# A change to a kernel

A Trainium2 kernel in raw Bass. Each change is traced through the code before it is run; then its result is given, and at the end why.

## The inputs

The reference program's inputs, by name, type and shape:

~~~text
x: float32 [4, 512, 512]
fside_BxS2xS2_0: float32 [4, 512, 512]
ctx_1024: float32 [4, 512, 256]
L0_ffn_gate_w: float32 [8, 512]
L0_ffn_w1: float32 [8, 512, 2048]
L0_ffn_b1: float32 [8, 2048]
L0_ffn_w2: float32 [8, 2048, 512]
L0_ffn_b2: float32 [8, 512]
~~~

## The kernel

This version passes the check below. Parts that the changes do not touch are left out, as marked.

~~~python
from contextlib import ExitStack
import concourse.bass as bass
from concourse import mybir
ALU = mybir.AluOpType
ACT = mybir.ActivationFunctionType
F32 = mybir.dt.float32
F32R = mybir.dt.float32r
BF16 = mybir.dt.bfloat16
U32 = mybir.dt.uint32
AX = mybir.AxisListType
ds = bass.ds
P = 128
# ... lines 13 to 28 left out
):
    B, T, D = x.shape
    O = gate_up.shape[1]
    I = ctx_w.shape[2]
    E, _, DFF = w1.shape
    TOPK = 2
    TT = T // P
    KD = D // P
    KI = I // P
# ... lines 38 to 53 stand in the diff
            return stack.enter_context(nc.sbuf_tensor(name, shape, dt))
        def sem(name):
            return ctx.enter_context(nc.semaphore(name))
        def each(name):
            return [sem(f"{name}{b}") for b in range(B)]
        slot = [ctx.enter_context(nc.psum_tensor(f"slot{i}", [P, 2, 512], F32)) for i in range(4)]
# ... lines 60 to 70 stand in the diff
        SLOTS = [uses.split() for uses in SLOT_USES]
        ALL_DRAINED = [len(uses) for uses in SLOTS]
        def place(use):
            for i, uses in enumerate(SLOTS):
# ... lines 75 to 82 stand in the diff
        neg_half = sb("neg_half", [P, 4])
        half = sb("half", [P, 4])
        euler = sb("euler", [P, TOPK * NT])
        gwt_hi = sb("gwt_hi", [P, KD, E], F32R)
        gwt_lo = sb("gwt_lo", [P, KD, E], F32R)
# ... lines 88 to 95 left out
        lk = sb("lk", [P, TOPK, NT])
        lmax = sb("lmax", [P, NT])
        lsub = sb("lsub", [P, TOPK, NT])
        lexp = sb("lexp", [P, TOPK, NT])
# ... lines 100 to 116 stand in the diff
        var_e = [batch_sb(f"var_e{c}_", [P, TT]) for c in (1, 2)]
        rstd = [batch_sb(f"rstd{c}_", [P, TT]) for c in (1, 2)]
        nmean = [batch_sb(f"nmean{c}_", [P, TT]) for c in (1, 2)]
        nmr = [batch_sb(f"nmr{c}_", [P, TT]) for c in (1, 2)]
        peak = [batch_sb("peak_x", [P, 2, KD]), batch_sb("peak_a", [P, 2, KI])]
        clip = batch_sb("clip", [P, 2, KD])
        crec = batch_sb("crec", [P, KD])
        ratio = batch_sb("ratio", [P, KD])
        sroot = batch_sb("sroot", [P, KD])
        smooth = batch_sb("smooth", [P, 2, KD])
# ... lines 127 to 149 stand in the diff
        filled = [sem(f"filled{i}") for i in range(4)]
        drained = [sem(f"drained{i}") for i in range(4)]
        dve_link = sem("dve_link")
        pool_link = sem("pool_link")
        gwt_ps, gwt_ready = sem("gwt_ps"), sem("gwt_ready")
        var_ready, rstd_ready, nmr_ready = each("var_ready"), each("rstd_ready"), each("nmr_ready")
        xn_ready, xn2_ready = each("xn_ready"), each("xn2_ready")
        ratio_ready, root_ready, smooth_ready = each("ratio_ready"), each("root_ready"), each("smooth_ready")
        srow_ready, wmul_ready = each("srow_ready"), each("wmul_ready")
# ... lines 159 to 178 stand in the diff
            sp.dma_start(gw_rows, gate_w).then_inc(gw_load, 16)
            def load_x(b):
                sp.dma_start(res[:, b * TT:(b + 1) * TT, :], x_v[b]).then_inc(x_load[b], 16)
            def load_w(b):
                sp.dma_start(wv[b][:, :, :], wt_v[b]).then_inc(w_load[b], 16)
# ... lines 184 to 191 left out
            for b in range(B):
                sp.dma_start(cv[b][:, :, :], cx_v[b]).then_inc(c_load[b], 16)
            sp.wait_ge(top_ready, 1)
# ... lines 195 to 228 stand in the diff
            for j in range(TT):
                sp.wait_ge(y_free, before + (B - 1) * TT + j + 1)
                sp.dma_start(out_v[B - 1, :, j, :], res[:, (B - 1) * TT + j, :]).then_inc(stored, 16)
            sp.wait_ge(stored, 16 * (B - 1 + TT))
        @block.gpsimd
        def _(pool):
            g = nc.gpsimd
            g.memset(ident[:, :], 0.0).then_inc(pool_link, 1)
# ... lines 237 to 321 left out
            add_residual(2, 1)
            add_residual(3, 0)
# ... lines 324 to 332 stand in the diff
            pe.wait_ge(consts_ready, 1)
            pe.wait_ge(gw_load, 16)
            for k in range(KD):
                last = t.transpose(bank[7][:, k * E:(k + 1) * E], gw_rows[:, k * P:(k + 1) * P], ident[0:E, 0:E])
            last.then_inc(gwt_ps, 1)
            pe.wait_ge(gwt_ready, 1)
            def fill(use):
# ... lines 340 to 345 stand in the diff
                pe.wait_ge(drained[i], n + 1)
            def raw_weight(b, h):
                pe.wait_ge(w_load[b], 16)
                ps, full = fill(f"w.{b}.{h}")
                for k in range(H):
                    for j in range(OT):
                        at = (H * h + k) * P
                        last = t.transpose(ps[:, k, j * P:(j + 1) * P], wv[b][:, j, at:at + P], ident[:, :])
                last.then_inc(full, 1)
            def raw_context(b):
                pe.wait_ge(c_load[b], 16)
                ps, full = fill(f"c.{b}")
                for k in range(KI):
                    for j in range(OT):
                        last = t.transpose(ps[:, k, j * P:(j + 1) * P], cv[b][:, j, k * P:(k + 1) * P], ident[:, :])
                last.then_inc(full, 1)
            def normed(b, h):
# ... lines 363 to 368 left out
                last.then_inc(full, 1)
# ... lines 370 to 402 left out
            def product(b, c, h):
# ... lines 404 to 408 left out
                for j in range(H):
                    at = (H * h + j) * P
                    for k in range(n):
                        last = t.matmul(ps[:, j, :], xq[b][:, k, at:at + P], wq[b][:, k, :],
                                        start=(k == 0), stop=(k == n - 1))
                last.then_inc(full, 1)
            def gated(b):
                ps, full = fill(f"a.{b}")
                for j in range(TT):
                    pe.wait_ge(a_ready[b], j + 1)
                    for k in range(KI):
                        last = t.transpose(ps[:, k, j * P:(j + 1) * P], xv[b][:, j, k * P:(k + 1) * P], ident[:, :])
                last.then_inc(full, 1)
            def normed2(b, h):
                ps, full = fill(f"y.{b}.{h}")
                for j in range(TT):
                    pe.wait_ge(xn2_ready[b], j + 1)
                    for k in range(H):
                        at = (H * h + k) * P
# ... lines 428 to 442 stand in the diff
                ps, full = fill("e")
                t.matmul(ps[:, 0, 0:E], logit_sum[:, 0:1].to_broadcast([E, P]), ident[0:E, 0:E],
                         start=True, stop=True).then_inc(full, 1)
            def logit_columns():
                for i in range(4):
                    pe.wait_ge(drained[i], ALL_DRAINED[i])
                for n in range(NT):
                    last = t.transpose(bank[3][:, n * E:(n + 1) * E],
                                       wsc_row[n // TT][0:E, n % TT * P:(n % TT + 1) * P], ident[0:E, 0:E])
                last.then_inc(logcol_ps, 1)
# ... lines 453 to 541 left out
            normed2(3, 1)
            router(2)
# ... lines 544 to 595 stand in the diff
            def normalise(b, c):
                act.wait_ge(nmr_ready[b], c)
# ... lines 598 to 600 left out
            sums = [0]
            def summed(ins):
                sums[0] += 1
                ins.then_inc(mom_link, 1)
                act.wait_ge(mom_link, sums[0])
            def moments(b, c):
                act.wait_ge(x_load[b], 16)
                for j in range(TT):
                    ins = s.activation(xv[b][:, j, :], res[:, b * TT + j, :], ACT.Identity,
# ... lines 610 to 618 left out
            def drain(use):
                i, n = place(use)
                act.wait_ge(filled[i], n + 1)
                return slot[i], drained[i]
            def keep_smooth_row(b, c):
                n = D if c == 1 else I
                ps, _ = drain(f"r{c}.{b}")
                s.copy(rows[b][:, 0:n], ps[:, 1, 0:n]).then_inc(srow_ready[b], 1)
            def round_x(b, c):
                n = D if c == 1 else I
                act.wait_ge(xscale_ready[b], c)
                for j in range(TT):
                    v = xv[b][:, j, 0:n]
                    s.activation(v, v, ACT.Copy, bias=ROUND, scale=rscale[b][:, 0, j:j + 1]).then_inc(xr_ready[b], 1)
            def integers_x(b, c, h):
                act.wait_ge(wmul_ready[b], OT * c)
                ps, empty = drain(f"xq{c}.{b}.{h}" if c == 1 else f"xq2.{b}")
                s.activation(xq[b][:, H * h:H * h + H, :], ps[:, :, :], ACT.Copy, bias=-ROUND).then_inc(empty, 1)
            def integers_w(b, c, h):
                ps, empty = drain(f"wq{c}.{b}.{h}" if c == 1 else f"wq2.{b}")
                s.activation(wq[b][:, H * h:H * h + H, :], ps[:, :, :], ACT.Copy, bias=-ROUND).then_inc(empty, 1)
            def keep_scale_row(b, c):
                ps, empty = drain(f"s{c}.{b}")
                s.copy(wsc_row[b][:, :], ps[:, 0, :]).then_inc(empty, 1)
            def gate(b, h):
                i, n = place(f"p1.{b}.{h}")
                act.wait_ge(drained[i], n + 1)
                for j in range(H * h, H * h + H):
# ... lines 647 to 662 stand in the diff
            moments(1, 1)
            normalise(0, 1)
# ... lines 665 to 713 left out
            integers_x(1, 2, 0)
            gate(3, 1)
            keep_smooth_row(2, 2)
# ... lines 717 to 723 stand in the diff
            keep_scale_row(2, 2)
            keep_logits(0)
            round_x(3, 2)
            keep_scale_row(3, 2)
            integers_x(3, 2, 0)
            integers_w(3, 2, 0)
# ... lines 730 to 772 stand in the diff
            chain = [0]
            def link(ins):
                chain[0] += 1
                ins.then_inc(dve_link, 1)
                dve.wait_ge(dve_link, chain[0])
# ... lines 778 to 780 left out
            v.tensor_tensor(gwt_lo[:, :, :], g_ps, gwt_hi[:, :, :].bitcast(F32), ALU.subtract).then_inc(gwt_ready, 1)
            def drain(use):
                i, n = place(use)
                dve.wait_ge(filled[i], n + 1)
                return slot[i], drained[i]
            def emptied(use):
                i, n = place(use)
                dve.wait_ge(drained[i], n + 1)
# ... lines 789 to 837 left out
            def smooth_x(b, c):
                n = D if c == 1 else I
                dve.wait_ge(srow_ready[b], c)
                ps, empty = drain(f"r{c}.{b}")
                row = ps[:, 0:1, 0:n].to_broadcast([P, TT, n])
                m = xv[b][:, :, 0:n]
                v.tensor_tensor(m, m, row, ALU.mult).then_inc(empty, 1)
# ... lines 845 to 849 left out
            def dequant(b, c, h):
                emptied(f"s{c}.{b}")
                ps, empty = drain(f"p{c}.{b}.{h}")
                dst = xv[b] if c == 1 else wv[b]
                for j in range(H):
                    ins = v.scalar_tensor_tensor(out=dst[:, H * h + j, :], in0=ps[:, j, :],
                                                 scalar=scale[b][:, 0, H * h + j:H * h + j + 1], in1=wsc_row[b][:, :],
                                                 op0=ALU.mult, op1=ALU.mult)
                ins.then_inc(empty, 1)
# ... lines 859 to 867 stand in the diff
                v.tensor_reduce(logit_sum[:, :], logit_part[:, :], AX.X, ALU.add).then_inc(sum_ready, 1)
                ps, empty = drain("e")
                v.tensor_copy(sum_row[:, :], ps[:, 0, 0:E]).then_inc(empty, 1)
# ... lines 871 to 873 left out
            def pick_logits():
# ... lines 875 to 880 left out
                for k in range(TOPK):
                    link(v.tensor_tensor(picked[:, :, :], cols,
                                         onehot[:, k:k + 1, :].to_broadcast([P, NT, E]), ALU.mult))
                    link(v.tensor_reduce(lk[:, k, :], picked[:, :, :], AX.X, ALU.add))
# ... lines 885 to 897 stand in the diff
            amax_w(1, 0)
            amax_w(1, 1)
# ... lines 900 to 971 left out
            keep_lo(2, 0)
            keep_lo(2, 1)
# ... lines 974 to 1030 stand in the diff
def kernel(**inputs):
    import numpy as np
# ... lines 1033 to 1036 left out
    for name in _INS:
        a = np.ascontiguousarray(inputs[name])
        arrays[f"in_{name}"] = a
        args.append(nc.dram_tensor(f"in_{name}", a.shape, mybir.dt.from_np(a.dtype), kind="ExternalInput").ap())
    args.append(nc.dram_tensor("out_x", _OUT, F32, kind="ExternalOutput").ap())
# ... lines 1042 to 1044 left out
~~~

## The check

Each version is built for the chip and then run in the instruction-level simulator with its race detector on. The run must end, and the outputs must be finite and agree with the reference within bounds. A version can fail by a data race, a semaphore race, a deadlock, NaN or inf, wrong values, a read of memory that it has not written, or a refusal by the build. The simulator fills memory that was never written with NaN and refuses most reads of bytes that still belong to an earlier tile.

## Change 1, to the kernel above

~~~diff
--- before.py
+++ after.py
@@ -38,16 +38,17 @@
     OT = O // P
     H = KD // 2
     NT = B * TT
-    FT = 4
-    GROUPS = DFF // (FT * P)
-    PAIRS = TOPK * GROUPS // 2
+    FW = 2 * P
+    EP = DFF // FW
+    PAIRS = TOPK * EP
+    NU = PAIRS * 2
     assert O == 2 * I and T == 512 and D == 512 and OT == TT == KD == 4
     x_v = x.rearrange("b (p j) d -> b p j d", j=TT)
     out_v = out.rearrange("b (p j) d -> b p j d", j=TT)
     wt_v = gate_up.rearrange("b (j p) d -> b p j d", p=P)
     cx_v = ctx_w.rearrange("b (j p) i -> b p j i", p=P)
-    w1_v = w1.rearrange("e (k p) (u f) -> e u p k f", p=P, f=P)
-    w2_v = w2.rearrange("e (u f) d -> e u f d", f=P)
+    w1_v = w1.rearrange("e (k p) (u f) -> e u p k f", p=P, f=FW)
+    w2_v = w2.rearrange("e (u r f) d -> e u f r d", r=2, f=P)
     b1_v = b1.rearrange("e (u f) -> e u f", f=P)
     with ExitStack() as ctx:
         def sb(name, shape, dt=F32, stack=ctx):
@@ -60,11 +61,11 @@
         bank = [slot[i // 2][:, i % 2, :] for i in range(8)]
         SLOT_USES = (
             ("w.3.0 c.1 x.2.1 p1.0.1 wq1.1.0 x.3.1 a.0 r1.3 p1.2.1 s1.3 wq1.3.0 xq1.3.1 p1.3.0 wq2.1 c.3 a.3 xq2.2 "
-             "r2.3 s2.3 wq2.3 p2.3.0 y.1.1 y.2.1 r.2 "),
+             "r2.3 s2.3 wq2.3 p2.3.0 y.1.1 y.2.1 r.2 e "),
             ("w.2.0 w.3.1 x.2.0 xq1.0.0 wq1.0.0 x.3.0 wq1.1.1 xq1.2.0 xq1.2.1 wq1.2.1 c.2 wq1.3.1 xq2.1 p2.1.0 "
-             "y.0.0 wq2.2 r.0 p2.2.1 p2.3.1 y.1.0 y.2.0 "),
+             "y.0.0 wq2.2 r.0 p2.2.1 p2.3.1 y.1.0 y.2.0 r.3 "),
             ("w.0.1 w.1.0 x.0.1 x.1.1 w.2.1 s1.0 r1.1 xq1.1.0 xq1.1.1 s1.1 p1.1.0 wq1.2.0 s1.2 p1.2.0 xq2.0 s2.0 "
-             "p2.0.0 a.2 s2.1 p2.1.1 xq2.3 r.1 y.3.1 r.3 e "),
+             "p2.0.0 a.2 s2.1 p2.1.1 xq2.3 r.1 y.3.1 "),
             ("w.0.0 w.1.1 x.0.0 x.1.0 r1.0 c.0 xq1.0.1 wq1.0.1 p1.0.0 r1.2 p1.1.1 r2.0 xq1.3.0 a.1 wq2.0 r2.1 "
              "p2.0.1 p1.3.1 r2.2 y.0.1 s2.2 p2.2.0 y.3.0 "),
         )
@@ -75,8 +76,11 @@
                 if use in uses:
                     return i, uses.index(use)
         res = sb("res", [P, NT, D])
-        xt_hi = sb("xt_hi", [P, KD, B * T], F32R)
-        xt_lo = sb("xt_lo", [P, KD, B * T], F32R)
+        N_OP = 14
+        B11H, B11L, B21H, B21L, B22H, B22L, T1H, T1L, T3H, T3L, T2H, T2L, T4L, T4H = range(N_OP)
+        HI_AT = ((B11H, B21H), (T1L, B22H))
+        LO_AT = ((B11L, B21L), (T3L, B22L))
+        FULL_AT = ((T2H, T4H), (T1H, T3H))
         ident = sb("ident", [P, P])
         ones = sb("ones", [P, P])
         iota8 = sb("iota8", [P, E])
@@ -100,17 +104,18 @@
         lden = sb("lden", [P, NT])
         lrec = sb("lrec", [P, NT])
         rw = sb("rw", [P, PAIRS, NT])
-        b1_rows = sb("b1_rows", [TOPK * GROUPS * FT, P])
+        b1_rows = sb("b1_rows", [NU, P])
         gelu_warm = sb("gelu_warm", [P, 1])
-        b1_col = sb("b1_col", [P, TOPK * GROUPS * FT])
+        b1_col = sb("b1_col", [P, NU])
+        b1_now = sb("b1_now", [P, 2])
         early = ExitStack()
         def batch_sb(name, shape, dt=F32):
             return [sb(f"{name}{b}", shape, dt, early) for b in range(B)]
+        xf = [sb(f"xf{tp}", [P, N_OP, H * T], F32, early) for tp in range(2)]
+        def part(tp, i, n=1):
+            return xf[tp][:, i:i + n, :].rearrange("p o t -> p (o t)")
         wv = batch_sb("wv", [P, OT, D])
         cv = batch_sb("cv", [P, OT, I])
-        xq = batch_sb("xq", [P, KD, T], BF16)
-        xv = batch_sb("xv", [P, TT, D])
-        wq = batch_sb("wq", [P, KD, O], BF16)
         wsc_row = batch_sb("wsc_row", [P, O])
         stats = batch_sb("stats", [P, TT, 6])
         mv = batch_sb("mv", [P, TT, 2])
@@ -127,23 +132,38 @@
         rmax = batch_sb("rmax", [P, 2, TT])
         scale = batch_sb("scale", [P, 2, TT])
         rscale = batch_sb("rscale", [P, 2, TT])
-        rows = [xq[b][:, :, :].bitcast(F32).rearrange("p k t -> p (k t)") for b in range(B)]
         gw_rows = wsc_row[0][0:E, :]
+        XV_AT = ((B11H, 2), (B21H, 2), (B22H, 2), (T2L, 2))
+        XQ_AT = (T2H, T1H, T3H, T2L)
+        WQ_AT = (T4H, T1L, T3L, T4L)
+        xv = [part(1, i, n).rearrange("p (j d) -> p j d", j=TT) for i, n in XV_AT]
+        rows = [part(0, i) for i in XQ_AT]
+        xq = [part(0, i).bitcast(BF16).rearrange("p (k t) -> p k t", k=KD) for i in XQ_AT]
+        wq = [part(0, i).bitcast(BF16).rearrange("p (k o) -> p k o", k=KD) for i in WQ_AT]
         early.close()
-        raw1 = sb("raw1", [P, FT, KD, P])
-        raw2 = sb("raw2", [P, FT, D])
-        w1_hi, w1_lo, w2_hi, w2_lo = [], [], [], []
-        def weight_set(h):
-            w1_hi.append(sb(f"w1_hi{h}", [P, FT, KD, P], F32R))
-            w1_lo.append(sb(f"w1_lo{h}", [P, FT, KD, P], F32R))
-            w2_hi.append(sb(f"w2_hi{h}", [P, FT, D], F32R))
-            w2_lo.append(sb(f"w2_lo{h}", [P, FT, D], F32R))
-        weight_set(0)
-        hid = [sb(f"hid{h}", [P, T]) for h in range(2)]
-        h_hi = [sb(f"h_hi{h}", [P, T], F32R) for h in range(2)]
-        h_lo = [sb(f"h_lo{h}", [P, T], F32R) for h in range(2)]
+        xo = [sb(f"xo{tp}", [P, N_OP, H, T], F32R) for tp in range(2)]
+        raw1 = sb("raw1", [P, KD, FW])
+        raw2 = sb("raw2", [P, 2, D])
+        ssum = sb("ssum", [P, 4, H, P])
+        a_hi = sb("a_hi", [P, 7, H, P], F32R)
+        a_lo = sb("a_lo", [P, 7, H, P], F32R)
+        w2_hi = sb("w2_hi", [P, 2, D], F32R)
+        w2_lo = sb("w2_lo", [P, 2, D], F32R)
         b2_row = sb("b2_row", [P, TOPK, D])
-        weight_set(1)
+        h_hi = sb("h_hi", [P, 4, T], F32R)
+        h_lo = sb("h_lo", [P, 4, T], F32R)
+        e1 = sb("e1", [P, T])
+        e2 = sb("e2", [P, T])
+        e3 = sb("e3", [P, T])
+        hid11 = sb("hid11", [P, T])
+        hid = (hid11, e3, e1, e2)
+        def block_a(f, h):
+            return raw1[:, H * h:H * h + H, f * P:f * P + P]
+        A11, A12, A21, A22 = block_a(0, 0), block_a(0, 1), block_a(1, 0), block_a(1, 1)
+        S1, S2, S3, S4 = (ssum[:, i, :, :] for i in range(4))
+        A_OF = (A11, S2, A12, S3, S1, A22, S4)
+        T_ORDER = (1, 3, 4, 5)
+        B_OF = ((B11H, B11L), (T2H, T2L), (B21H, B21L), (T3H, T3L), (T1H, T1L), (T4H, T4L), (B22H, B22L))
         consts_ready = sem("consts_ready")
         x_load, w_load, c_load, gw_load = each("x_load"), each("w_load"), each("c_load"), sem("gw_load")
         mom_link = sem("mom_link")
@@ -159,20 +179,24 @@
         xscale_ready, wscale_ready = each("xscale_ready"), each("wscale_ready")
         xr_ready, wr_ready = each("xr_ready"), each("wr_ready")
         silu_ready, a_ready, res_added = each("silu_ready"), each("a_ready"), each("res_added")
-        hi_ready = each("hi_ready")
+        hi_ready, lo_ready, full_ready = each("hi_ready"), each("lo_ready"), each("full_ready")
+        tsum_ready = [sem(f"tsum_ready{tp}") for tp in range(2)]
+        thi_ready = [sem(f"thi_ready{tp}") for tp in range(2)]
+        t_ready = [sem(f"t_ready{tp}") for tp in range(2)]
         sum_ready, top_ready = sem("sum_ready"), sem("top_ready")
         logcol_ps, lsub_ready, lexp_ready = sem("logcol_ps"), sem("lsub_ready"), sem("lexp_ready")
-        raw1_load = [sem(f"raw1_load{s}") for s in range(FT)]
-        raw2_load = [sem(f"raw2_load{s}") for s in range(FT)]
+        raw1_load, raw2_load = sem("raw1_load"), sem("raw2_load")
         b1_load, b2_load = sem("b1_load"), sem("b2_load")
         b1_ps, b1_ready = sem("b1_ps"), sem("b1_ready")
-        raw_in = sem("raw_in")
-        w_hi_ready, w_ready = sem("w_hi_ready"), sem("w_ready")
-        up_ready, hid_ready, h_ready = sem("up_ready"), sem("hid_ready"), sem("h_ready")
+        raw1_in, raw2_in = sem("raw1_in"), sem("raw2_in")
+        sums_ready, a_hi_ready, a_ops_ready = sem("sums_ready"), sem("a_hi_ready"), sem("a_ops_ready")
+        w2_hi_ready, w2_ready, w2_free = sem("w2_hi_ready"), sem("w2_ready"), sem("w2_free")
+        prod_done, e1_ready, comb_ready = sem("prod_done"), sem("e1_ready"), sem("comb_ready")
+        hid_ready, h_ready = sem("hid_ready"), sem("h_ready")
         y_ready, y_free = sem("y_ready"), sem("y_free")
         stored = sem("stored")
-        up_bank, y_bank = bank[0:2], bank[4:8]
-        STEPS = FT * B
+        x_bank, p_bank, w_bank, y_bank = bank[0], bank[1], bank[2], bank[4:8]
+        b1_bank = bank[3][:, 2 * P:2 * P + NU]
         block = ctx.enter_context(nc.Block())
         @block.sync
         def _(sp):
@@ -195,34 +219,30 @@
             def value_of(k):
                 return sp.value_load(top_i[0:1, k:k + 1], min_val=0, max_val=E - 1)
             expert = [value_of(0)]
-            def load_unit(e, u, s):
-                sp.dma_start(raw1[:, s, :, :], w1_v[ds(e, 1), ds(u, 1)].rearrange("e u p k f -> (e u p) k f")
-                             ).then_inc(raw1_load[s], 16)
-                sp.dma_start(raw2[:, s, :], w2_v[ds(e, 1), ds(u, 1)].rearrange("e u f d -> (e u f) d")
-                             ).then_inc(raw2_load[s], 16)
-            for s in range(FT):
-                load_unit(expert[0], s, s)
-                if s == 1:
-                    expert.append(value_of(1))
-                    for k in range(TOPK):
-                        sp.dma_start(b1_rows[k * GROUPS * FT:(k + 1) * GROUPS * FT, :],
-                                     b1_v[ds(expert[k], 1)].rearrange("e u f -> (e u) f")).then_inc(b1_load, 16)
+            def load_w1(p):
+                sp.dma_start(raw1[:, :, :], w1_v[ds(expert[p // EP], 1), p % EP].rearrange("e p k f -> (e p) k f")
+                             ).then_inc(raw1_load, 16)
+            def load_w2(p):
+                sp.dma_start(raw2[:, :, :], w2_v[ds(expert[p // EP], 1), p % EP].rearrange("e f r d -> (e f) r d")
+                             ).then_inc(raw2_load, 16)
+            load_w1(0)
+            load_w2(0)
+            expert.append(value_of(1))
+            for k in range(TOPK):
+                sp.dma_start(b1_rows[2 * k * EP:2 * (k + 1) * EP, :],
+                             b1_v[ds(expert[k], 1)].rearrange("e u f -> (e u) f")).then_inc(b1_load, 16)
             for k in range(TOPK):
                 sp.dma_start(b2_row[:, k, :], b2[ds(expert[k], 1), :].to_broadcast([P, D])).then_inc(b2_load, 16)
-            for s in range(FT):
-                sp.wait_ge(raw1_load[s], 16)
-                sp.sem_inc(raw_in, 1)
-                sp.wait_ge(raw2_load[s], 16)
-                sp.sem_inc(raw_in, 1)
-            for g in range(1, TOPK * GROUPS):
-                for s in range(FT):
-                    sp.wait_ge(w_ready, 2 * ((g - 1) * FT + s) + 2)
-                    load_unit(expert[g // GROUPS], (g % GROUPS) * FT + s, s)
-                    sp.wait_ge(raw1_load[s], 16 * (g + 1))
-                    sp.sem_inc(raw_in, 1)
-                    sp.wait_ge(raw2_load[s], 16 * (g + 1))
-                    sp.sem_inc(raw_in, 1)
-            before = TT + (TOPK * GROUPS - 1) * NT
+            for p in range(1, PAIRS):
+                sp.wait_ge(a_ops_ready, 7 * p)
+                load_w1(p)
+                sp.wait_ge(w2_ready, 2 * p)
+                load_w2(p)
+                sp.wait_ge(raw1_load, 16 * (p + 1))
+                sp.sem_inc(raw1_in, 1)
+                sp.wait_ge(raw2_load, 16 * (p + 1))
+                sp.sem_inc(raw2_in, 1)
+            before = TT + (PAIRS - 1) * NT
             for b in range(B - 1):
                 sp.wait_ge(y_free, before + (b + 1) * TT)
                 sp.dma_start(out_v[b], res[:, b * TT:(b + 1) * TT, :]).then_inc(stored, 16)
@@ -324,9 +344,71 @@
             add_residual(3, 1)
             inv_std(2, 2)
             inv_std(3, 2)
+            def operand_sums(tp, router_use):
+                even, odd = 2 * tp, 2 * tp + 1
+                slot_i, n = place(router_use)
+                pool.wait_ge(full_ready[even], 1)
+                pool.wait_ge(full_ready[odd], 1)
+                pool.wait_ge(filled[slot_i], n + 1)
+                g.tensor_tensor(part(tp, T1L), part(tp, T1H), part(tp, T2H), ALU.subtract).then_inc(tsum_ready[tp], 1)
+                pool.wait_ge(full_ready[odd], 2)
+                pool.wait_ge(tsum_ready[tp], 1)
+                g.tensor_tensor(part(tp, T2L), part(tp, T3H), part(tp, T1L), ALU.subtract).then_inc(tsum_ready[tp], 1)
+                g.tensor_tensor(part(tp, T3L), part(tp, T3H), part(tp, T1H), ALU.subtract).then_inc(tsum_ready[tp], 1)
+                pool.wait_ge(full_ready[even], 2)
+                pool.wait_ge(tsum_ready[tp], 2)
+                g.tensor_tensor(part(tp, T4L), part(tp, T4H), part(tp, T2L), ALU.subtract).then_inc(tsum_ready[tp], 1)
+            operand_sums(0, "r.1")
             pool.wait_ge(lsub_ready, TOPK)
             g.tensor_tensor(lexp[:, :, :].rearrange("p k n -> p (k n)"), euler[:, :],
                             lsub[:, :, :].rearrange("p k n -> p (k n)"), ALU.pow).then_inc(lexp_ready, 1)
+            def hid_lo(p, tp, i):
+                pool.wait_ge(hid_ready, 8 + 8 * (2 * p + tp) + 2 * i + 2)
+                g.tensor_tensor(h_lo[:, i, :], hid[i][:, :], h_hi[:, i, :].bitcast(F32), ALU.subtract
+                                ).then_inc(h_ready, 1)
+            def weight_sums(p):
+                pool.wait_ge(raw1_in, p + 1)
+                g.tensor_tensor(S1, A21, A22, ALU.add).then_inc(sums_ready, 1)
+                pool.wait_ge(sums_ready, 4 * p + 5)
+                g.tensor_tensor(S2, S1, A11, ALU.subtract).then_inc(sums_ready, 1)
+                g.tensor_tensor(S3, A11, A21, ALU.subtract).then_inc(sums_ready, 1)
+                pool.wait_ge(sums_ready, 4 * p + 6)
+                g.tensor_tensor(S4, A12, S2, ALU.subtract).then_inc(sums_ready, 1)
+            def weight_lo(p, i):
+                pool.wait_ge(a_hi_ready, 7 * p + 7 + i + 1)
+                g.tensor_tensor(a_lo[:, i, :, :], A_OF[i], a_hi[:, i, :, :].bitcast(F32), ALU.subtract
+                                ).then_inc(a_ops_ready, 1)
+            def down_lo(p, n, f):
+                pool.wait_ge(w2_hi_ready, 2 * p + 2 + n + 1)
+                g.tensor_tensor(w2_lo[:, f, :], raw2[:, f, :], w2_hi[:, f, :].bitcast(F32), ALU.subtract
+                                ).then_inc(w2_ready, 1)
+            def pair(p, first, final):
+                for i in range(4):
+                    hid_lo(p, 0, i)
+                if first:
+                    operand_sums(1, "r.3")
+                if not final:
+                    weight_sums(p)
+                    weight_lo(p, 0)
+                hid_lo(p, 1, 0)
+                if not final:
+                    weight_lo(p, 1)
+                    weight_lo(p, 2)
+                hid_lo(p, 1, 1)
+                if not final:
+                    weight_lo(p, 3)
+                hid_lo(p, 1, 2)
+                hid_lo(p, 1, 3)
+                if not final:
+                    weight_lo(p, 4)
+                    weight_lo(p, 5)
+                    weight_lo(p, 6)
+                    down_lo(p, 0, 1)
+                    down_lo(p, 1, 0)
+            pair(0, True, False)
+            with pool.Fori(1, PAIRS - 1) as p:
+                pair(p, False, False)
+            pair(PAIRS - 1, False, True)
         @block.tensor
         def _(pe):
             t = nc.tensor
@@ -340,6 +422,9 @@
                 i, n = place(use)
                 if n:
                     pe.wait_ge(drained[i], n)
+                    before = SLOTS[i][n - 1].split(".")
+                    if before[0] == "y":
+                        pe.wait_ge(full_ready[int(before[1])], int(before[2]) + 1)
                 return slot[i], filled[i]
             def emptied(use):
                 i, n = place(use)
@@ -428,15 +513,16 @@
                         last = t.transpose(ps[:, k, j * P:(j + 1) * P], xv[b][:, j, at:at + P], ident[:, :])
                 last.then_inc(full, 1)
             def router(b):
-                emptied(f"y.{b}.0")
-                emptied(f"y.{b}.1")
                 ps, full = fill(f"r.{b}")
-                at, n = b * T, 0
-                for k in range(KD):
-                    for a, v in ((gwt_hi, xt_hi), (gwt_hi, xt_lo), (gwt_lo, xt_hi)):
-                        last = t.matmul(ps[0:E, 0, :], a[:, k, :], v[:, k, at:at + T],
-                                        start=(n == 0), stop=(n == 3 * KD - 1))
-                        n += 1
+                n = 0
+                for h in range(KD // H):
+                    pe.wait_ge(lo_ready[b], h + 1)
+                    hi, lo = HI_AT[b % 2][h], LO_AT[b % 2][h]
+                    for k in range(H):
+                        for a, v in ((gwt_hi, hi), (gwt_hi, lo), (gwt_lo, hi)):
+                            last = t.matmul(ps[0:E, 0, :], a[:, H * h + k, :], xo[b // 2][:, v, k, :],
+                                            start=(n == 0), stop=(n == 3 * KD - 1))
+                            n += 1
                 last.then_inc(full, 1)
             def expert_sums():
                 pe.wait_ge(sum_ready, 1)
@@ -544,52 +630,67 @@
             router(3)
             expert_sums()
             logit_columns()
-            def up(group, h, f, at):
-                pe.wait_ge(w_ready, 2 * (group * FT + f) + 1)
+            for b in (2, 3):
+                pe.wait_ge(full_ready[b], KD // H)
+            def strassen(p, tp, i, dst, start, first):
+                if tp == 0:
+                    pe.wait_ge(a_ops_ready, 7 * p + i + 1)
+                if first and i in T_ORDER:
+                    pe.wait_ge(t_ready[tp], T_ORDER.index(i) + 1)
+                hi, lo = B_OF[i]
                 n = 0
-                for k in range(KD):
-                    for a, v in ((w1_hi, xt_hi), (w1_hi, xt_lo), (w1_lo, xt_hi)):
-                        last = t.matmul(up_bank[f % 2][:, :], a[h][:, f, k, :], v[:, k, ds(at, T)],
-                                        start=(n == 0), stop=(n == 3 * KD - 1))
+                for k in range(H):
+                    for a, v in ((a_hi, hi), (a_hi, lo), (a_lo, hi)):
+                        last = t.matmul(dst, a[:, i, k, :], xo[tp][:, v, k, :], start=(start and n == 0),
+                                        stop=(n == 3 * H - 1), skip_group_check=True)
                         n += 1
-                last.then_inc(up_ready, 1)
-            def down(group, h, f, b):
-                pe.wait_ge(w_ready, 2 * (group * FT + f) + 2)
-                pe.wait_ge(h_ready, group * STEPS + b * FT + f + 1)
+                last.then_inc(prod_done, 1)
+            def down(p, tp, s, i, f, start):
+                q = 2 * p + tp
+                pe.wait_ge(h_ready, 4 + 4 * q + i + 1)
                 for j in range(TT):
-                    if f == 0:
-                        pe.wait_ge(y_free, group * NT + b * TT + j + 1)
+                    if start:
+                        pe.wait_ge(y_free, 8 * q + TT * s + j + 1)
                     n = 0
                     for a, v in ((h_hi, w2_hi), (h_hi, w2_lo), (h_lo, w2_hi)):
-                        last = t.matmul(y_bank[j][:, :], a[f % 2][:, j * P:(j + 1) * P], v[h][:, f, :],
-                                        start=(f == 0 and n == 0), stop=(f == FT - 1 and n == 2),
+                        last = t.matmul(y_bank[j][:, :], a[:, i, j * P:(j + 1) * P], v[:, f, :],
+                                        start=(start and n == 0), stop=(not start and n == 2),
                                         skip_group_check=True)
                         n += 1
-                    if f == FT - 1:
+                    if not start:
                         last.then_inc(y_ready, 1)
-            def pair_of_groups(p, final):
-                for h in range(2):
-                    group = 2 * p + h
-                    with pe.Fori(0, B - 1) as b:
-                        for f in range(FT):
-                            if f < FT - 1:
-                                up(group, h, f + 1, b * T)
-                            else:
-                                up(group, h, 0, b * T + T)
-                            down(group, h, f, b)
-                    for f in range(FT):
-                        if f < FT - 1:
-                            up(group, h, f + 1, (B - 1) * T)
-                        elif not (final and h):
-                            up(group + 1, 1 - h, 0, 0)
-                        down(group, h, f, B - 1)
-            up(0, 0, 0, 0)
+                return last
+            def pair(p, first, final):
+                for tp in range(2):
+                    q = 2 * p + tp
+                    pe.wait_ge(hid_ready, 8 * q + 2)
+                    strassen(p, tp, 0, x_bank, True, first)
+                    pe.wait_ge(comb_ready, 5 * q + 4)
+                    strassen(p, tp, 1, p_bank, True, first)
+                    pe.wait_ge(e1_ready, q + 1)
+                    strassen(p, tp, 2, x_bank, False, first)
+                    pe.wait_ge(comb_ready, 5 + 5 * q + 1)
+                    strassen(p, tp, 3, p_bank, False, first)
+                    pe.wait_ge(comb_ready, 5 * q + 5)
+                    strassen(p, tp, 4, w_bank, True, first)
+                    pe.wait_ge(comb_ready, 5 + 5 * q + 2)
+                    strassen(p, tp, 5, p_bank, False, first)
+                    pe.wait_ge(comb_ready, 5 + 5 * q + 3)
+                    strassen(p, tp, 6, w_bank, False, first)
+                    if tp == 0:
+                        pe.wait_ge(w2_ready, 2 * p + 2)
+                    down(p, tp, 0, 0, 0, True)
+                    down(p, tp, 0, 2, 1, False)
+                    last = down(p, tp, 1, 1, 1, True)
+                    if tp == 1 and not final:
+                        last.then_inc(w2_free, 1)
+                    down(p, tp, 1, 3, 0, False)
             pe.wait_ge(b1_load, 16 * TOPK)
-            t.transpose(bank[2][:, 0:TOPK * GROUPS * FT], b1_rows[:, :],
-                        ident[0:TOPK * GROUPS * FT, 0:TOPK * GROUPS * FT]).then_inc(b1_ps, 1)
-            with pe.Fori(0, PAIRS - 1) as p:
-                pair_of_groups(p, False)
-            pair_of_groups(PAIRS - 1, True)
+            t.transpose(b1_bank, b1_rows[:, :], ident[0:NU, 0:NU]).then_inc(b1_ps, 1)
+            pair(0, True, False)
+            with pe.Fori(1, PAIRS - 1) as p:
+                pair(p, False, False)
+            pair(PAIRS - 1, False, True)
         @block.scalar
         def _(act):
             s = nc.scalar
@@ -647,16 +748,28 @@
                     s.activation(xv[b][:, j, 0:I], xv[b][:, j, 0:I], ACT.Silu).then_inc(silu_ready[b], 1)
             def keep_hi(b, h):
                 ps, _ = drain(f"y.{b}.{h}")
-                s.copy(xt_hi[:, H * h:H * h + H, b * T:b * T + T], ps[:, :, :]).then_inc(hi_ready[b], 1)
+                s.copy(xo[b // 2][:, HI_AT[b % 2][h], :, :], ps[:, :, :]).then_inc(hi_ready[b], 1)
+            def keep_full(b, h):
+                ps, _ = drain(f"y.{b}.{h}")
+                s.copy(part(b // 2, FULL_AT[b % 2][h]), ps[:, :, :].rearrange("p k t -> p (k t)")
+                       ).then_inc(full_ready[b], 1)
+            def operand_hi(tp, at, sums):
+                hi, lo = at
+                act.wait_ge(tsum_ready[tp], sums)
+                s.copy(xo[tp][:, hi, :, :].rearrange("p k t -> p (k t)"), part(tp, lo)).then_inc(thi_ready[tp], 1)
+            def operands_hi(tp):
+                operand_hi(tp, (T2H, T2L), 2)
+                operand_hi(tp, (T3H, T3L), 3)
+                operand_hi(tp, (T1H, T1L), 3)
+                operand_hi(tp, (T4H, T4L), 4)
             def keep_logits(b):
                 ps, empty = drain(f"r.{b}")
                 s.activation(wsc_row[b][0:E, :], ps[0:E, 0, :], ACT.Copy, accum_out=logit_part[:, b:b + 1]
                              ).then_inc(empty, 1)
-            def split_hi(f):
-                act.wait_ge(raw1_load[f], 16)
-                s.copy(w1_hi[0][:, f], raw1[:, f]).then_inc(w_hi_ready, 1)
-                act.wait_ge(raw2_load[f], 16)
-                s.copy(w2_hi[0][:, f], raw2[:, f]).then_inc(w_hi_ready, 1)
+            def weight_hi(i):
+                s.copy(a_hi[:, i, :, :], A_OF[i]).then_inc(a_hi_ready, 1)
+            def down_hi(f):
+                s.copy(w2_hi[:, f, :], raw2[:, f, :]).then_inc(w2_hi_ready, 1)
             act.wait_ge(consts_ready, 1)
             s.preload_act_table(ACT.Silu)
             moments(0, 1)
@@ -717,7 +830,9 @@
             normalise(0, 2)
             round_x(2, 2)
             keep_hi(0, 0)
+            keep_full(0, 0)
             keep_hi(0, 1)
+            keep_full(0, 1)
             integers_x(2, 2, 0)
             integers_w(2, 2, 0)
             keep_smooth_row(3, 2)
@@ -730,43 +845,89 @@
             normalise(1, 2)
             keep_hi(1, 0)
             keep_hi(1, 1)
+            keep_full(1, 0)
+            keep_full(1, 1)
             normalise(2, 2)
             normalise(3, 2)
             keep_hi(2, 0)
             keep_hi(2, 1)
+            keep_full(2, 0)
+            keep_full(2, 1)
             keep_logits(1)
             keep_hi(3, 0)
             keep_hi(3, 1)
+            operand_hi(0, (T2H, T2L), 2)
             keep_logits(2)
+            operand_hi(0, (T3H, T3L), 3)
+            operand_hi(0, (T1H, T1L), 3)
+            operand_hi(0, (T4H, T4L), 4)
             keep_logits(3)
-            split_hi(0)
-            for f in range(1, FT):
-                split_hi(f)
+            keep_full(3, 0)
+            keep_full(3, 1)
             s.activation(gelu_warm[:, :], half[:, 0:1], ACT.Gelu_apprx_tanh)
+            act.wait_ge(raw1_load, 16)
+            weight_hi(0)
+            act.wait_ge(sums_ready, 2)
+            weight_hi(1)
+            weight_hi(2)
+            act.wait_ge(sums_ready, 4)
+            weight_hi(3)
+            weight_hi(4)
+            weight_hi(5)
+            weight_hi(6)
+            act.wait_ge(raw2_load, 16)
+            down_hi(1)
+            down_hi(0)
             act.wait_ge(b1_ps, 1)
-            s.copy(b1_col[:, :], bank[2][:, 0:TOPK * GROUPS * FT]).then_inc(b1_ready, 1)
+            s.copy(b1_col[:, :], b1_bank).then_inc(b1_ready, 1)
             act.wait_ge(b1_ready, 1)
-            def pair_of_groups(p, final):
-                for h in range(2):
-                    group = 2 * p + h
-                    with act.Fori(0, B) as b:
-                        for f in range(FT):
-                            act.wait_ge(up_ready, group * STEPS + b * FT + f + 1)
-                            col = group * FT + f
-                            bias = b1_col[:, ds(col, 1)]
-                            s.activation(hid[f % 2][:, :], up_bank[f % 2][:, :], ACT.Gelu_apprx_tanh,
-                                         bias=bias).then_inc(hid_ready, 1)
-                            s.activation(h_hi[f % 2][:, :], up_bank[f % 2][:, :], ACT.Gelu_apprx_tanh,
-                                         bias=bias).then_inc(hid_ready, 1)
-                            nxt = 1 - h
-                            if f == 2 and not (final and h):
-                                n = (group + 1) * FT + b
-                                act.wait_ge(raw_in, 2 * n + 2)
-                                s.copy(w1_hi[nxt][:, ds(b, 1)], raw1[:, ds(b, 1)]).then_inc(w_hi_ready, 1)
-                                s.copy(w2_hi[nxt][:, ds(b, 1)], raw2[:, ds(b, 1)]).then_inc(w_hi_ready, 1)
-            with act.Fori(0, PAIRS - 1) as p:
-                pair_of_groups(p, False)
-            pair_of_groups(PAIRS - 1, True)
+            def gelu(p, i, f, src):
+                bias = b1_now[:, f:f + 1]
+                s.activation(h_hi[:, i, :], src, ACT.Gelu_apprx_tanh, bias=bias).then_inc(hid_ready, 1)
+                s.activation(hid[i][:, :], src, ACT.Gelu_apprx_tanh, bias=bias).then_inc(hid_ready, 1)
+            def pair(p, first, final):
+                for tp in range(2):
+                    q = 2 * p + tp
+                    refill = tp == 1 and not final
+                    def next_hi(i):
+                        if refill:
+                            act.wait_ge(prod_done, 14 * p + 7 + i + 1)
+                            weight_hi(i)
+                    act.wait_ge(prod_done, 7 * q + 1)
+                    act.wait_ge(h_ready, 4 + 4 * q)
+                    s.copy(e1[:, :], x_bank).then_inc(e1_ready, 1)
+                    if tp == 0:
+                        s.copy(b1_now[:, :], b1_col[:, ds(2 * p, 2)]).then_inc(b1_ready, 1)
+                        act.wait_ge(b1_ready, p + 2)
+                    if refill:
+                        act.wait_ge(sums_ready, 4 * p + 8)
+                    next_hi(0)
+                    act.wait_ge(prod_done, 7 * q + 3)
+                    gelu(p, 0, 0, x_bank)
+                    next_hi(1)
+                    next_hi(2)
+                    act.wait_ge(comb_ready, 5 + 5 * q + 3)
+                    gelu(p, 1, 1, e3[:, :])
+                    next_hi(3)
+                    act.wait_ge(comb_ready, 5 + 5 * q + 4)
+                    gelu(p, 2, 1, e1[:, :])
+                    act.wait_ge(comb_ready, 5 + 5 * q + 5)
+                    gelu(p, 3, 0, e2[:, :])
+                    for i in (4, 5, 6):
+                        next_hi(i)
+                    if first and tp == 0:
+                        operands_hi(1)
+                    if refill:
+                        act.wait_ge(raw2_in, p + 1)
+                        act.wait_ge(w2_free, p + 1)
+                        down_hi(1)
+                        act.wait_ge(y_ready, 16 * p + 16)
+                        down_hi(0)
+            act.sem_inc(hid_ready, 8)
+            pair(0, True, False)
+            with act.Fori(1, PAIRS - 1) as p:
+                pair(p, False, False)
+            pair(PAIRS - 1, False, True)
         @block.vector
         def _(dve):
             v = nc.vector
@@ -859,9 +1020,16 @@
             def keep_lo(b, h):
                 ps, empty = drain(f"y.{b}.{h}")
                 dve.wait_ge(hi_ready[b], h + 1)
-                v.tensor_tensor(xt_lo[:, H * h:H * h + H, b * T:b * T + T], ps[:, :, :],
-                                xt_hi[:, H * h:H * h + H, b * T:b * T + T].bitcast(F32), ALU.subtract
-                                ).then_inc(empty, 1)
+                hi, lo = xo[b // 2][:, HI_AT[b % 2][h], :, :], xo[b // 2][:, LO_AT[b % 2][h], :, :]
+                v.tensor_tensor(lo, ps[:, :, :], hi.bitcast(F32), ALU.subtract).then_inc(lo_ready[b], 1)
+                dve.wait_ge(lo_ready[b], h + 1)
+                dve.sem_inc(empty, 1)
+            def operands_lo(tp):
+                dve.wait_ge(tsum_ready[tp], 4)
+                for n, (hi, lo) in enumerate(((T2H, T2L), (T3H, T3L), (T1H, T1L), (T4H, T4L))):
+                    dve.wait_ge(thi_ready[tp], n + 1)
+                    whole = xo[tp][:, lo, :, :].rearrange("p k t -> p (k t)")
+                    v.tensor_tensor(whole, part(tp, lo), part(tp, hi), ALU.subtract).then_inc(t_ready[tp], 1)
             def choose_experts():
                 for b in range(B):
                     emptied(f"r.{b}")
@@ -885,13 +1053,27 @@
                 link(v.tensor_tensor(lmax[:, :], lk[:, 0, :], lk[:, 1, :], ALU.max))
                 for k in range(TOPK):
                     v.tensor_tensor(lsub[:, k, :], lk[:, k, :], lmax[:, :], ALU.subtract).then_inc(lsub_ready, 1)
-            def split_lo(f):
-                dve.wait_ge(w_hi_ready, 2 * f + 1)
-                v.tensor_tensor(w1_lo[0][:, f], raw1[:, f], w1_hi[0][:, f].bitcast(F32), ALU.subtract
-                                ).then_inc(w_ready, 1)
-                dve.wait_ge(w_hi_ready, 2 * f + 2)
-                v.tensor_tensor(w2_lo[0][:, f], raw2[:, f], w2_hi[0][:, f].bitcast(F32), ALU.subtract
-                                ).then_inc(w_ready, 1)
+            def weight_lo(i):
+                dve.wait_ge(a_hi_ready, i + 1)
+                v.tensor_tensor(a_lo[:, i, :, :], A_OF[i], a_hi[:, i, :, :].bitcast(F32), ALU.subtract
+                                ).then_inc(a_ops_ready, 1)
+            def weight_sum(n, dst, a, b, op):
+                v.tensor_tensor(dst, a, b, op).then_inc(sums_ready, 1)
+                dve.wait_ge(sums_ready, n)
+            def first_weights():
+                dve.wait_ge(raw1_load, 16)
+                weight_sum(1, S1, A21, A22, ALU.add)
+                weight_sum(2, S2, S1, A11, ALU.subtract)
+                weight_lo(0)
+                weight_sum(3, S3, A11, A21, ALU.subtract)
+                weight_sum(4, S4, A12, S2, ALU.subtract)
+                for i in range(1, 7):
+                    weight_lo(i)
+                dve.wait_ge(raw2_load, 16)
+                for n, f in enumerate((1, 0)):
+                    dve.wait_ge(w2_hi_ready, n + 1)
+                    v.tensor_tensor(w2_lo[:, f, :], raw2[:, f, :], w2_hi[:, f, :].bitcast(F32), ALU.subtract
+                                    ).then_inc(w2_ready, 1)
             dve.sem_inc(y_free, TT)
             amax_w(0, 0)
             amax_w(0, 1)
@@ -974,57 +1156,56 @@
             keep_lo(3, 0)
             keep_lo(3, 1)
             choose_experts()
+            operands_lo(0)
             pick_logits()
-            split_lo(0)
-            for f in range(1, FT):
-                split_lo(f)
+            first_weights()
             dve.wait_ge(lexp_ready, 1)
             link(v.tensor_tensor(lden[:, :], lexp[:, 0, :], lexp[:, 1, :], ALU.add))
             link(v.reciprocal(lrec[:, :], lden[:, :]))
             for p in range(PAIRS):
-                ins = v.tensor_tensor(rw[:, p, :], lexp[:, p * TOPK // PAIRS, :], lrec[:, :], ALU.mult)
+                ins = v.tensor_tensor(rw[:, p, :], lexp[:, p // EP, :], lrec[:, :], ALU.mult)
             link(ins)
-            def pair_of_groups(p, final):
-                for h in range(2):
-                    group = 2 * p + h
-                    last_group = final and h == 1
-                    with dve.Fori(0, B) as b:
-                        for f in range(FT):
-                            step = group * STEPS + b * FT + f
-                            dve.wait_ge(hid_ready, 2 * step + 2)
-                            v.tensor_tensor(h_lo[f % 2][:, :], hid[f % 2][:, :], h_hi[f % 2][:, :].bitcast(F32),
-                                            ALU.subtract).then_inc(h_ready, 1)
-                            nxt = 1 - h
-                            if f == 2 and not last_group:
-                                n = (group + 1) * FT + b
-                                dve.wait_ge(w_hi_ready, 2 * n + 2)
-                                v.tensor_tensor(w1_lo[nxt][:, ds(b, 1)], raw1[:, ds(b, 1)],
-                                                w1_hi[nxt][:, ds(b, 1)].bitcast(F32), ALU.subtract
-                                                ).then_inc(w_ready, 1)
-                                v.tensor_tensor(w2_lo[nxt][:, ds(b, 1)], raw2[:, ds(b, 1)],
-                                                w2_hi[nxt][:, ds(b, 1)].bitcast(F32), ALU.subtract
-                                                ).then_inc(w_ready, 1)
-                            if last_group and f < TOPK:
-                                for j in range(TT):
-                                    k = f
-                                    r = res[:, ds(b * TT + j, 1), :].rearrange("p o d -> p (o d)")
-                                    ins = v.scalar_tensor_tensor(
-                                        out=r, in0=b2_row[:, k, :], scalar=rw[:, k * (PAIRS // TOPK), ds(b * TT + j, 1)],
-                                        in1=r, op0=ALU.mult, op1=ALU.add)
-                                ins.then_inc(dve_link, 1)
-                                dve.wait_ge(dve_link, chain[0] + TOPK * b + f + 1)
+            dve.sem_inc(comb_ready, 5)
+            dve.sem_inc(h_ready, 4)
+            def pair(p, first, final):
+                for tp in range(2):
+                    q = 2 * p + tp
+                    def combine(dst, src, other):
+                        v.tensor_tensor(dst[:, :], src, other[:, :], ALU.add).then_inc(comb_ready, 1)
+                    dve.wait_ge(prod_done, 7 * q + 2)
+                    dve.wait_ge(e1_ready, q + 1)
+                    dve.wait_ge(h_ready, 4 + 4 * q)
+                    combine(e2, p_bank, e1)
+                    dve.wait_ge(prod_done, 7 * q + 4)
+                    combine(e3, p_bank, e1)
+                    dve.wait_ge(prod_done, 7 * q + 5)
+                    dve.wait_ge(comb_ready, 5 + 5 * q + 2)
+                    combine(e3, w_bank, e3)
+                    dve.wait_ge(prod_done, 7 * q + 6)
+                    combine(e1, p_bank, e1)
+                    dve.wait_ge(prod_done, 7 * q + 7)
+                    combine(e2, w_bank, e2)
+                    if tp == 1:
+                        dve.wait_ge(y_free, TT + NT * p + 2 * TT)
+                        for k in range(TOPK):
+                            r = res[:, ds(p, 1), :].rearrange("p o d -> p (o d)")
+                            weight = rw[:, k * EP, ds(p, 1)]
+                            v.scalar_tensor_tensor(out=r, in0=b2_row[:, k, :], scalar=weight, in1=r,
+                                                   op0=ALU.mult, op1=ALU.add).then_inc(dve_link, 1)
+                            dve.wait_ge(dve_link, chain[0] + TOPK * p + k + 1)
+                    for s in range(2):
                         for j in range(TT):
-                            dve.wait_ge(y_ready, group * NT + b * TT + j + 1)
-                            r = res[:, ds(b * TT + j, 1), :].rearrange("p o d -> p (o d)")
-                            ins = v.scalar_tensor_tensor(
-                                out=r, in0=y_bank[j][:, :], scalar=rw[:, p, ds(b * TT + j, 1)] if final else
-                                rw[:, ds(p, 1), ds(b * TT + j, 1)].rearrange("p a b -> p (a b)"),
-                                in1=r, op0=ALU.mult, op1=ALU.add)
-                            ins.then_inc(y_free, 1)
+                            n = (2 * tp + s) * TT + j
+                            dve.wait_ge(y_ready, NT * p + n + 1)
+                            r = res[:, n, :]
+                            v.scalar_tensor_tensor(out=r, in0=y_bank[j][:, :],
+                                                   scalar=rw[:, ds(p, 1), n:n + 1].rearrange("p a b -> p (a b)"),
+                                                   in1=r, op0=ALU.mult, op1=ALU.add).then_inc(y_free, 1)
             dve.wait_ge(b2_load, 16 * TOPK)
-            with dve.Fori(0, PAIRS - 1) as p:
-                pair_of_groups(p, False)
-            pair_of_groups(PAIRS - 1, True)
+            pair(0, True, False)
+            with dve.Fori(1, PAIRS - 1) as p:
+                pair(p, False, False)
+            pair(PAIRS - 1, False, True)
 LINKS = 44
 _INS = ["x", "fside_BxS2xS2_0", "ctx_1024", "L0_ffn_gate_w", "L0_ffn_w1", "L0_ffn_b1", "L0_ffn_w2", "L0_ffn_b2"]
 _OUT = (4, 512, 512)
~~~

### Trace

1. Hunks in order.
- Constants: FT/GROUPS give way to FW=256, EP, PAIRS=TOPK*EP, NU; new w1/w2 views.
- SLOT_USES: `r.3` moves to slot 1 and `e` to slot 0.
- SBUF: xt_hi/xt_lo give way to `xf`, aliased by `xo` with 14 parts per tile pair (tp); xv, xq, wq and rows become views of xf. New raw1, raw2, ssum, a_hi/a_lo, e1..e3, h_hi/h_lo.
- Semaphores: full_ready, tsum_ready[tp], thi_ready[tp], t_ready[tp], prod_done, comb_ready and others. Banks: x=0, p=1, w=2, y=4..7; b1 sits in bank 3, columns 256 on.
- SP: per-pair w1/w2 loads.
- Pool: operand_sums, hid_lo, weight_sums, weight_lo, down_lo.
- PE: fill gets a full_ready wait; router, strassen, down and pair are new.
- ACT: keep_full, operand_hi, operands_hi, weight_hi, gelu, pair.
- DVE: keep_lo, operands_lo, weight_lo, first_weights, pair.

2. Algebra. `A_OF = (A11, S2, A12, S3, S1, A22, S4)` meets B11, T2, B21, T3, T1, T4, B22. Pool forms T1=B12-B11, T2=B22-T1, T3=B22-B12, T4=B21-T2. The x bank gives P1+P2=C11. e2 starts as P1+P6, e3 as that plus P7, then plus P5, which is C22. e1 becomes U3+A22*T4=C21; e2 gains P5+P3, which is C12. gelu uses bias columns 0,1,1,0 for C11, C22, C21, C12, and down pairs (0,f0),(2,f1) and (1,f1),(3,f0). The result is the right product.

3. Slot reuse. Does `keep_lo` releasing a slot let PE overwrite what keep_full still reads? fill adds `pe.wait_ge(full_ready[int(before[1])], int(before[2]) + 1)` after any y use. For r.2 in slot 0 the predecessor is y.2.1, so full_ready[2]>=2; ACT runs keep_full(2,1) before keep_logits(1), so no cycle arises. For r.3 the predecessor is y.2.0. The last y uses, y.3.*, are covered by `for b in (2, 3)`. This reuse is ordered.

4. Bank sharing. ACT's keep_full(1,0) and DVE's keep_lo(1,0) both read slot y.1.0 once hi_ready[1] is 1, with nothing ordering them. The Trainium skill's PSUM page counts reads by two engines in one bank and quadrant as a collision. They are reads of unchanged data; whether the check flags that is not shown. Likewise the b1 transpose writes bank 3 columns 256 on while DVE may still be picking logits there; the definition of `cols` is left out. Both stay possible faults.

5. Aliases for tp 0. keep_lo(1,0) writes T3L, formerly wq[2]. Slot 1 places p2.2.1 before y.1.0, so that matmul is behind. Pool's T1L write waits `filled[slot_i], n + 1` for r.1, after the router read the T1L hi part. T2H is overwritten only at tsum>=2, T3H and T1H at 3, T4H at 4. operands_lo waits tsum>=4 and thi. For tp 0 the waits for T1 to T4 are in place.

6. Steady-state counts. For q=0, strassen 0 needs hid_ready>=2, and `act.sem_inc(hid_ready, 8)` covers it. For q=5 it needs 42 = 8+8*4+2, the second gelu read of x_bank in q=4. p_bank reuse needs comb 5q+4, and with the initial 5 this is the fourth combine of q-1. y_free 8q+4s+j+1 with the initial 4 names the previous user of bank j. These counts fit.

7. Weight refill. weight_hi for p+1 waits prod_done 14p+7+i+1, the tp 1 product i. Pool's order, weight_lo 0, hid 0, weight_lo 1,2, hid 1, weight_lo 3, hid 2,3, weight_lo 4..6, matches ACT's. w2 f=1 is freed by w2_free and f=0 by y_ready 16p+16. SP reloads raw1 at a_ops 7p. No cycle appears.

8. Operands for tp 1, first pair. Who makes them ready? PE in `pair(0, True, False)` reaches tp=1, and strassen(0, 1, 1, p_bank, True, True) has i=1 in T_ORDER, so it executes `pe.wait_ge(t_ready[1], 1)`. Pool runs `operand_sums(1, "r.3")`, raising tsum_ready[1] to 4. ACT runs `operands_hi(1)` in tp 0, raising thi_ready[1] to 4.

The only increment of t_ready is in operands_lo: `.then_inc(t_ready[tp], 1)`, on DVE. The calls: `operands_lo(0)` stands between choose_experts and pick_logits. DVE's `pair(p, first, final)` never uses `first`; its body goes from the five combines to the b2 update and the y loop, with no operands_lo(1). The function is new in this diff, so left-out unchanged lines cannot call it, and no printed line does.

9. Consequence by hand. q=0 finishes: the products reach prod_done 7, DVE makes five combines, and down drains 8 y results. At q=1 strassen 0 gives prod_done 8, ACT copies x_bank to e1, and PE stops at t_ready[1]>=1 with value 0. DVE stops at `prod_done, 7 * q + 2` = 9. ACT may still do weight_hi(0) if the sums are there, then stops at prod_done 10. Pool may get through weight_lo(0) and then stops at hid_lo(0,1,0). SP stops waiting for y_free, or at a_ops 14. DVE is behind a wait that only PE can meet, and holds no later operands_lo(1) even if released. Nothing can move.

10. Weighing. The missing t_ready[1] increments stop the run on every schedule. The bank sharing of step 4 is met earlier but is only possible as a reported fault, since its bytes are disjoint or only read. The forecast is a hang, with PE stuck at the first tp 1 product that needs T2.

Verdict before the run: it deadlocks (chance of passing: 3 in 100).

### Result

The version failed with a data race.

~~~text
PsumBankConflict: PSUM bank conflict (core 0): DVE READ(slot1) and the earlier Activation READ(slot1) both use PSUM bank 2, partitions 0-31, and nothing orders them: the earlier instruction is Activation instruction #139 and engine DVE is only synchronized with Activation instructions through #138.
Prior Instruction I-2818 : ACT TensorCopy wait:S[filled1]>=15 out=[dt.float32@xf0_set+10240:[[14336, 128], [1, 1024]]] in=[dt.float32@slot1_set:[[1024, 128], [1, 1024]]]  update:S[full_ready0]++1
Current Instruction I-3452 : DVE TensorTensor wait:S[hi_ready0]>=1 out=[dt.float32r@xo0_set+1024:[[14336, 128], [1, 1024]]] in=[dt.float32@slot1_set:[[1024, 128], [1, 1024]], dt.float32@xo0_set:[[14336, 128], [1, 1024]]] op=AluOpType.subtract  update:S[lo_ready0]++1
~~~

## Why change 1 failed

Another version passed the same check. Against the failing version (the hunks that bear on the fault; 5 others are left out):

~~~diff
--- before.py
+++ after.py
@@ -179,7 +181,7 @@
         xscale_ready, wscale_ready = each("xscale_ready"), each("wscale_ready")
         xr_ready, wr_ready = each("xr_ready"), each("wr_ready")
         silu_ready, a_ready, res_added = each("silu_ready"), each("a_ready"), each("res_added")
-        hi_ready, lo_ready, full_ready = each("hi_ready"), each("lo_ready"), each("full_ready")
+        lo_ready = each("lo_ready")
         tsum_ready = [sem(f"tsum_ready{tp}") for tp in range(2)]
         thi_ready = [sem(f"thi_ready{tp}") for tp in range(2)]
         t_ready = [sem(f"t_ready{tp}") for tp in range(2)]
@@ -196,7 +198,7 @@
         y_ready, y_free = sem("y_ready"), sem("y_free")
         stored = sem("stored")
         x_bank, p_bank, w_bank, y_bank = bank[0], bank[1], bank[2], bank[4:8]
-        b1_bank = bank[3][:, 2 * P:2 * P + NU]
+        b1_bank = bank[7][:, 0:NU]
         block = ctx.enter_context(nc.Block())
         @block.sync
         def _(sp):
@@ -677,6 +677,8 @@
                     strassen(p, tp, 5, p_bank, False, first)
                     pe.wait_ge(comb_ready, 5 + 5 * q + 3)
                     strassen(p, tp, 6, w_bank, False, first)
+                    if first and tp == 0:
+                        pe.wait_ge(b1_ready, 1)
                     if tp == 0:
                         pe.wait_ge(w2_ready, 2 * p + 2)
                     down(p, tp, 0, 0, 0, True)
@@ -746,17 +748,14 @@
                 act.wait_ge(drained[i], n + 1)
                 for j in range(H * h, H * h + H):
                     s.activation(xv[b][:, j, 0:I], xv[b][:, j, 0:I], ACT.Silu).then_inc(silu_ready[b], 1)
-            def keep_hi(b, h):
-                ps, _ = drain(f"y.{b}.{h}")
-                s.copy(xo[b // 2][:, HI_AT[b % 2][h], :, :], ps[:, :, :]).then_inc(hi_ready[b], 1)
-            def keep_full(b, h):
-                ps, _ = drain(f"y.{b}.{h}")
-                s.copy(part(b // 2, FULL_AT[b % 2][h]), ps[:, :, :].rearrange("p k t -> p (k t)")
-                       ).then_inc(full_ready[b], 1)
+            def keep_block(b, h):
+                ps, empty = drain(f"y.{b}.{h}")
+                s.copy(xo[b // 2][:, HI_AT[b % 2][h], :, :], ps[:, :, :])
+                s.copy(part(b // 2, FULL_AT[b % 2][h]), ps[:, :, :].rearrange("p k t -> p (k t)")).then_inc(empty, 1)
             def operand_hi(tp, at, sums):
                 hi, lo = at
                 act.wait_ge(tsum_ready[tp], sums)
-                s.copy(xo[tp][:, hi, :, :].rearrange("p k t -> p (k t)"), part(tp, lo)).then_inc(thi_ready[tp], 1)
+                s.copy(whole(tp, hi), part(tp, lo)).then_inc(thi_ready[tp], 1)
             def operands_hi(tp):
                 operand_hi(tp, (T2H, T2L), 2)
                 operand_hi(tp, (T3H, T3L), 3)
@@ -829,10 +828,8 @@
             keep_smooth_row(2, 2)
             normalise(0, 2)
             round_x(2, 2)
-            keep_hi(0, 0)
-            keep_full(0, 0)
-            keep_hi(0, 1)
-            keep_full(0, 1)
+            keep_block(0, 0)
+            keep_block(0, 1)
             integers_x(2, 2, 0)
             integers_w(2, 2, 0)
             keep_smooth_row(3, 2)
@@ -1018,18 +1009,16 @@
                                                  op0=ALU.mult, op1=ALU.mult)
                 ins.then_inc(empty, 1)
             def keep_lo(b, h):
-                ps, empty = drain(f"y.{b}.{h}")
-                dve.wait_ge(hi_ready[b], h + 1)
-                hi, lo = xo[b // 2][:, HI_AT[b % 2][h], :, :], xo[b // 2][:, LO_AT[b % 2][h], :, :]
-                v.tensor_tensor(lo, ps[:, :, :], hi.bitcast(F32), ALU.subtract).then_inc(lo_ready[b], 1)
-                dve.wait_ge(lo_ready[b], h + 1)
-                dve.sem_inc(empty, 1)
+                emptied(f"y.{b}.{h}")
+                tp, p = b // 2, b % 2
+                v.tensor_tensor(whole(tp, LO_AT[p][h]), part(tp, FULL_AT[p][h]),
+                                whole(tp, HI_AT[p][h]).bitcast(F32), ALU.subtract).then_inc(lo_ready[b], 1)
             def operands_lo(tp):
                 dve.wait_ge(tsum_ready[tp], 4)
                 for n, (hi, lo) in enumerate(((T2H, T2L), (T3H, T3L), (T1H, T1L), (T4H, T4L))):
                     dve.wait_ge(thi_ready[tp], n + 1)
-                    whole = xo[tp][:, lo, :, :].rearrange("p k t -> p (k t)")
-                    v.tensor_tensor(whole, part(tp, lo), part(tp, hi), ALU.subtract).then_inc(t_ready[tp], 1)
+                    v.tensor_tensor(whole(tp, lo), part(tp, lo), whole(tp, hi).bitcast(F32), ALU.subtract
+                                    ).then_inc(t_ready[tp], 1)
             def choose_experts():
                 for b in range(B):
                     emptied(f"r.{b}")
@@ -1201,6 +1190,8 @@
                             v.scalar_tensor_tensor(out=r, in0=y_bank[j][:, :],
                                                    scalar=rw[:, ds(p, 1), n:n + 1].rearrange("p a b -> p (a b)"),
                                                    in1=r, op0=ALU.mult, op1=ALU.add).then_inc(y_free, 1)
+                    if first and tp == 0:
+                        operands_lo(1)
             dve.wait_ge(b2_load, 16 * TOPK)
             pair(0, True, False)
             with dve.Fori(1, PAIRS - 1) as p:
~~~

`keep_full(0, 0)` and `keep_lo(0, 0)` read the same bank with nothing between them. ACT issues `keep_hi(0, 0)`, which raises `hi_ready[0]`, then `keep_full(0, 0)`, which reads slot1 again and raises only `full_ready[0]`. DVE's `keep_lo` waits `dve.wait_ge(hi_ready[b], h + 1)`, so I-3452 is ordered after ACT #138, likely the keep_hi copy, but not after #139, I-2818. `y.0.0` is the fifteenth use of slot1, hence `filled1>=15`; slot1 starts at bank 2.

The deciding rule is in the message and the Trainium skill's PSUM page: two engines on one bank and quadrant must be ordered, reads against reads included. The passing kernel held the same DVE read, but `keep_hi` was ACT's only read of the slot, so `hi_ready` covered it.

The repair cures it. `keep_block` makes both copies and raises `empty` on the second; `keep_lo` waits `emptied(f"y.{b}.{h}")` and subtracts from the SBUF copy `part(tp, FULL_AT[p][h])`, so DVE no longer reads that bank for a `y` use. A chip would be harmed wherever the two reads overlap: that page measures `PSUM_COLLISION` and wrong data for colliding reads. The failing version on a chip was not run.

The trace in hindsight. Step 4 found this hazard, for `y.1.0` instead of the reported `y.0.0`, and cited the right rule. It then let it go: "whether the check flags that is not shown". The check fails a version for a data race, and the cited page counts reads against reads. Step 10 compounded this with "its bytes are disjoint or only read", which that rule makes irrelevant, and called a missing order merely possible. `hi_ready` rises before `keep_full`, so no schedule orders the pair, and it comes before any expert pair.

Step 8 stands by the printed code: `t_ready[1]` had no increment. That hang was not run; the passing version adds `operands_lo(1)` under `if first and tp == 0`. Step 4's other suspicion, the b1 transpose in bank 3, is likely real but not run. The passing version uses `bank[7][:, 0:NU]` and has PE wait `b1_ready` before `down` uses that bank. Step 9's "y_free" stop for SP was loose: that wait follows the whole load loop.

To carry over. When a change adds a second read of a PSUM slot on one engine, check that the other engine's wait covers the last of those reads; two unordered reads of one bank and quadrant by two engines are already a conflict.
